# A change to a kernel

A Trainium2 kernel in raw Bass. Each change is traced through the code before it is run; then its result is given, and at the end why.

## The inputs

The reference program's inputs, by name, type and shape:

~~~text
x: float32 [2, 48, 48, 384]
L0_conv_in_proj_w: float32 [768, 384]
L0_conv_conv_w: float32 [768, 1, 3, 3]
L0_conv_conv_b: float32 [768]
L0_conv_x_proj_weight: float32 [4, 44, 192]
L0_conv_dt_projs_weight: float32 [4, 192, 12]
L0_conv_dt_projs_bias: float32 [4, 192]
L0_conv_A_logs: float32 [768, 16]
L0_conv_Ds: float32 [768]
L0_conv_out_norm_w: float32 [768]
L0_conv_out_norm_b: float32 [768]
L0_conv_out_proj_w: float32 [384, 768]
L1_conv_W_qkv: float32 [384, 1152]
L1_conv_gp_w: float32 [20, 384]
L1_conv_t_param: float32 [1]
L1_conv_W_proj: float32 [384, 384]
L3_conv_qkv_w: float32 [384, 1152]
L3_conv_qkv_b: float32 [1152]
L3_conv_proj_w: float32 [384, 384]
L3_conv_proj_b: float32 [384]
L3_conv_rel_pos_h: float32 [63, 64]
L3_conv_rel_pos_w: float32 [63, 64]
~~~

## The kernel

This version passes the check below. Parts that the changes do not touch are left out, as marked.

~~~python
import concourse.bass as bass
from concourse import mybir
from contextlib import ExitStack
F32 = mybir.dt.float32
BF16 = mybir.dt.bfloat16
ALU = mybir.AluOpType
ACT = mybir.ActivationFunctionType
AX = mybir.AxisListType
B, H, W, C = 2, 48, 48, 384
L = H * W
T = B * L
CT = C // 128
GN_GROUP = C // 32
CI = 2 * C
K = 4
D_IN = CI // K
NS = 16
R = 12
KINDS = 3
LEFT = D_IN - 128
NH1, D1, GP = 12, 32, 20
NH3, D3 = 6, 64
QT = L // 128
BY, BX = 8, 16
NBX = W // BX
HALF = H // BY // 2
# ... lines 27 to 32 stand in the diff
    def __enter__(self):
        self.stack.__enter__()
        return self
    def sb(self, name, shape, dt=F32):
        return self.stack.enter_context(self.nc.sbuf_tensor(f"{self.name}_{name}", shape, dt))
    def psum(self, name, shape, dt=F32):
        return self.stack.enter_context(self.nc.psum_tensor(f"{self.name}_{name}", shape, dt))
    def sem(self, name):
        s = self.nc.alloc_semaphore(f"{self.name}_{name}")
        self.sems.append(s)
        return s
    def __exit__(self, *a):
        self.stack.__exit__(*a)
        if a[0] is None:
            self.nc.clear_and_free_semaphores(self.sems)
            self.nc.all_engine_barrier()
def cols(ap, width):
    return ap.rearrange("p (n w) -> p n w", w=width)
def spans(total, width):
    return [(s, min(width, total - s)) for s in range(0, total, width)]
def to_channels(nc, x, xc, ident):
    with Phase(nc, "tc") as ph:
        tok = ph.sb("tok", [128, 2, C])
        idn = ph.sb("idn", [128, 128])
        xcm = ph.sb("xcm", [128, CT, T])
        ps = [ph.psum(f"ps{r}", [128, CT, 128]) for r in range(2)]
# ... lines 59 to 62 left out
        with nc.Block() as block:
            @block.sync
            def _(sp):
# ... lines 66 to 68 left out
                with sp.Fori(1, T // 256) as i:
# ... lines 70 to 72 left out
                sp.wait_ge(s_copied, T // 128)
# ... lines 74 to 76 left out
            def _(pe):
# ... lines 78 to 87 left out
                with pe.Fori(1, T // 256) as i:
# ... lines 89 to 91 left out
            def _(dve):
                with dve.Fori(0, T // 256) as i:
# ... lines 94 to 96 left out
def to_tokens(nc, xc, out, ident):
    with Phase(nc, "tt") as ph:
# ... lines 99 to 101 left out
        ps = [ph.psum(f"ps{r}", [128, CT, 128]) for r in range(2)]
        s_idn, s_turned, s_copied = (ph.sem(n) for n in ("idn", "turned", "copied"))
        s_chn = [ph.sem(f"chn{r}") for r in range(2)]
        s_out = [ph.sem(f"out{r}") for r in range(2)]
        xc_v = xc.rearrange("(t p) (n w) -> n p t w", p=128, w=128)
        out_v = out.rearrange("(n p) c -> n p c", p=128)
        with nc.Block() as block:
            @block.sync
            def _(sp):
# ... lines 111 to 113 left out
                with sp.Fori(1, T // 256) as i:
# ... lines 115 to 118 left out
            def _(pe):
# ... lines 120 to 129 left out
                with pe.Fori(1, T // 256) as i:
# ... lines 131 to 133 left out
            def _(dve):
                def copy(i, r, peeled):
                    dve.wait_ge(s_turned, 2 * i + r + 1)
                    if not peeled:
                        dve.wait_ge(s_out[r], 16 * i)
# ... lines 139 to 141 left out
                with dve.Fori(1, T // 256) as i:
# ... lines 143 to 145 left out
            def _(act):
                with act.Fori(0, T // 256) as i:
                    for r in range(2):
                        act.wait_ge(s_copied, 2 * i + r + 1)
                        act.dma_start(out_v[2 * i + r], tok[:, r, :]).then_inc(s_out[r], 16)
                for r in range(2):
                    act.wait_ge(s_out[r], 16 * (T // 256))
def rows_first(ap):
    return ap.rearrange("p (b y x) -> p y b x", b=NBX, y=BY)
def group_norm(nc, tag, xc, xn, gmat, blocks=False, eps=1e-5):
    NCH = 6
    NPIECE = L // BROW if blocks else 1
    with Phase(nc, f"gn{tag}") as ph:
# ... lines 159 to 169 left out
        ps = ph.psum("ps", [128, 2, CT, B])
        s_gm, s_mv, s_mean, s_spread, s_var, s_std, s_xn, s_out, s_link = (
# ... lines 172 to 175 left out
        with nc.Block() as block:
            @block.sync
            def _(sp):
# ... lines 179 to 181 left out
                for t in range(CT):
                    sp.wait_ge(s_xn, B * NPIECE * (t + 1))
                    sp.dma_start(xn_v[t], xo[:, t, :, :]).then_inc(s_out, 16)
                sp.wait_ge(s_out, 16 * CT)
            @block.vector
            def _(dve):
# ... lines 188 to 210 left out
                for t in range(CT):
                    for b in range(B):
                        for s, w in spans(L, L // NPIECE):
# ... lines 214 to 216 left out
                            dve.tensor_scalar(dst, src, mean[:, t, b:b + 1], rstd[:, t, b:b + 1],
                                              ALU.subtract, ALU.mult).then_inc(s_xn, 1)
# ... lines 219 to 248 left out
def conv_inputs(nc, xn, w_in, params, ident, u):
    PE_TAPS, V_TAPS = 3, 6
    with Phase(nc, "ci") as ph:
# ... lines 252 to 261 left out
        s_w, s_zero, s_projected, s_placed, s_diag, s_conv, s_taps, s_silu, s_out0, s_out1 = (
            ph.sem(n) for n in "w zero in pad diag conv taps u out0 out1".split())
        s_out = [s_out0, s_out1]
        s_x = [ph.sem(f"x{t}") for t in range(CT)]
        units = [(k, kind) for k in range(K) for kind in range(KINDS)]
        with nc.Block() as block:
            @block.sync
            def _(sp):
# ... lines 270 to 275 left out
                for n, (k, kind) in enumerate(units):
                    sp.wait_ge(s_silu, NC0 * (n + 1))
                    sp.dma_start(u[n], ut[:, n % 2, :]).then_inc(s_out[n % 2], 16)
                for r in range(2):
                    sp.wait_ge(s_out[r], 16 * len(units) // 2)
# ... lines 281 to 357 left out
            def _(act):
                act.wait_ge(s_zero, 1)
                act.wait_ge(s_w, 48)
                def place(n, chunks):
                    for c in chunks:
# ... lines 363 to 367 left out
                        act.activation(pad[:, n % 2, 8 * c + 1:8 * c + 9, 1:W + 1],
                                       pi[m % 2][:, :].rearrange("p (y x) -> p y x", x=W), ACT.Copy).then_inc(s_placed, 1)
                def finish(n, chunks):
                    k, kind = units[n]
                    if n >= 2:
                        act.wait_ge(s_out[n % 2], 16 * (n // 2))
# ... lines 374 to 385 left out
def scan_inputs(nc, u, w_x, w_dt, params, dt_out, du_out, b_out, c_out):
# ... lines 387 to 389 left out
    WC = 512
# ... lines 391 to 394 left out
    with Phase(nc, "si") as ph:
# ... lines 396 to 402 left out
        rest = ph.sb("rest", [96, 2, WC])
# ... lines 404 to 410 left out
        ps = ph.psum("ps", [128, 8, WC])
# ... lines 412 to 421 left out
        with nc.Block() as block:
# ... lines 423 to 452 left out
            def _(pe):
                pe.wait_ge(s_const, 48)
                def x_dbl(k):
                    pe.wait_ge(s_u[k % 2], 16 * (k // 2 + 1))
                    for c, (at, w) in enumerate(parts):
                        m = NP * k + c
                        if m >= RING:
                            pe.wait_ge(s_cd, m - RING + 1)
                            pe.wait_ge(s_part0, m - RING + 1)
                            pe.wait_ge(s_rest, m - RING + 1)
# ... lines 463 to 481 left out
            def _(act):
                act.wait_ge(s_const, 48)
                act.wait_ge(s_turn, 1)
                def rows(k):
# ... lines 486 to 489 left out
                    for c, (at, w) in enumerate(parts):
                        m = NP * k + c
                        act.wait_ge(s_xdbl, m + 1)
                        act.activation(bp[0][64:64 + HB, at:at + w], bank(c)[64:64 + HB, 0:w], ACT.Copy).then_inc(s_part0, 1)
                        act.activation(cd[0:D0 + ND, k % 2, at:at + w], bank(c)[0:D0 + ND, 0:w], ACT.Copy).then_inc(s_cd, 1)
                        act.wait_ge(s_rest, m + 1)
                        act.activation(bp[1][64:64 + HB, at:at + w], rest[64:64 + HB, c % 2, 0:w],
                                       ACT.Copy).then_inc(s_part1, 1)
# ... lines 498 to 521 left out
            def _(dve):
                def rows(k):
                    for c, (at, w) in enumerate(parts):
# ... lines 525 to 528 left out
                        dve.tensor_tensor(rest[64:64 + HB, c % 2, 0:w], bank(c)[64:64 + HB, 0:w],
                                          bp[0][64:64 + HB, at:at + w], ALU.subtract).then_inc(s_rest, 1)
                        dve.wait_ge(s_part1, m + 1)
                        dve.tensor_tensor(bp[2][64:64 + HB, at:at + w], rest[64:64 + HB, c % 2, 0:w],
                                          bp[1][64:64 + HB, at:at + w], ALU.subtract).then_inc(s_part2, 1)
# ... lines 534 to 558 left out
def selective_scan(nc, u, dt_in, du_in, b_in, c_in, params, sel, ident, y):
# ... lines 560 to 567 left out
    with Phase(nc, "ss") as ph:
# ... lines 569 to 579 left out
        ps = ph.psum("ps", [128, 8, 512])
# ... lines 581 to 583 left out
        s_pb, s_out = ([ph.sem(f"{n}{r}") for r in range(2)] for n in ("pb", "out"))
# ... lines 585 to 592 left out
        with nc.Block() as block:
            @block.sync
            def _(sp):
# ... lines 596 to 598 left out
                def rows(k):
# ... lines 600 to 611 left out
                def store(g):
                    sp.wait_ge(s_y_taken, g + 1)
                    j, h = g // TH, g % TH
                    sp.dma_start(y[j, :, HL * h:HL * (h + 1)], yt[:, g % 2, :]).then_inc(s_out[g % 2], 16)
# ... lines 616 to 640 left out
                for r in range(2):
                    sp.wait_ge(s_out[r], 16 * (len(thirds) // 2))
            @block.gpsimd
            def _(pool):
                pool.sem_inc(s_product, RING)
# ... lines 646 to 656 left out
            def _(pe):
                pe.sem_inc(s_gathered, RING)
# ... lines 659 to 704 left out
            def _(act):
# ... lines 706 to 708 left out
                act.activation(a_rate[:, :, :, :], a_exp[:, :, :, :], ACT.Copy, scale=-1.0).then_inc(s_rate, 1)
# ... lines 710 to 715 left out
                def take(g):
                    act.wait_ge(s_gathered, NS * (g + 1) + RING)
                    if g >= 2:
                        act.wait_ge(s_out[g % 2], 16 * (g // 2))
                    act.activation(yt[:, g % 2, :], y_ps, ACT.Copy).then_inc(s_y_taken, 1)
# ... lines 721 to 732 left out
            def _(dve):
                dve.sem_inc(s_drive, 1)
                dve.sem_inc(s_state, RING)
# ... lines 736 to 774 left out
def norm_project(nc, y, norm_w, norm_b, w_out, xc, out, eps=1e-5):
    NT = CI // 128
    with Phase(nc, "np") as ph:
# ... lines 778 to 792 left out
        (s_w, s_ones, s_turned, s_mean, s_centred, s_squared, s_var, s_std, s_rstd, s_scaled, s_affine, s_projected, s_sum, s_out) = (
            ph.sem(n) for n in "w ones turned mean yc sq var std rstd scaled yn o sum out".split())
        s_y_loaded = [ph.sem(f"y{r}") for r in range(2)]
        s_x = [ph.sem(f"x{b}") for b in range(B)]
        N = B * NC0
# ... lines 798 to 802 left out
        with nc.Block() as block:
            @block.sync
            def _(sp):
# ... lines 806 to 808 left out
                for b in range(B):
                    for j in range(NT):
# ... lines 811 to 813 left out
                        for lo, hi, tile, p0, _ in sources(j, b):
                            sp.dma_start(raw[lo:hi, n % 2, :], y[tile, p0:p0 + hi - lo, :]).then_inc(s_y_loaded[n % 2], 16)
                    sp.dma_start(x[:, b, :, :], xc_v[b]).then_inc(s_x[b], 16)
                for b in range(B):
                    sp.wait_ge(s_sum, CT * NC0 * (b + 1))
                    sp.dma_start(out_v[b], x[:, b, :, :]).then_inc(s_out, 16)
                sp.wait_ge(s_out, 16 * B)
# ... lines 821 to 830 left out
            def _(dve):
# ... lines 832 to 846 left out
                def center(m):
# ... lines 848 to 851 left out
                    for j in range(NT):
                        dve.tensor_tensor(yc[:, m % 3, j, :], yr[:, j, c * CH:(c + 1) * CH], pm[:, :],
                                          ALU.subtract).then_inc(s_centred, 1)
# ... lines 855 to 945 left out
WIN_C = 20
MAX_F32 = 3.4028234663852886e38
def box_similarity(nc, xc, xn, out, band, norm):
# ... lines 949 to 953 left out
    with Phase(nc, "box") as ph:
# ... lines 955 to 973 left out
        s_band, s_zero, s_padded, s_sum1, s_sum2, s_num, s_pe, s_div, s_link, s_pool = (
            ph.sem(n) for n in "band zero padded sum1 sum2 num pe div link pool".split())
        s_xin = [ph.sem(f"xin{r}") for r in range(2)]
        s_res = [ph.sem(f"res{r}") for r in range(2)]
        s_out = [ph.sem(f"out{r}") for r in range(2)]
# ... lines 979 to 981 left out
        with nc.Block() as block:
            @block.sync
            def _(sp):
# ... lines 985 to 992 left out
                for u, (b, t) in enumerate(units):
                    sp.wait_ge(s_done, NCH * (u + 1))
                    sp.dma_start(out_v[b, t], xres[:, u % 2, :]).then_inc(s_out[u % 2], 16)
                    if u + 2 < len(units):
                        sp.wait_ge(s_out[u % 2], 16 * (u // 2 + 1))
                        sp.dma_start(xres[:, u % 2, :], xc_v[units[u + 2][0], units[u + 2][1]])\
                          .then_inc(s_res[u % 2], 16)
                for r in range(2):
                    sp.wait_ge(s_out[r], 16 * (len(units) // 2))
# ... lines 1002 to 1019 left out
            def _(act):
# ... lines 1021 to 1028 left out
                for u, (b, t) in enumerate(units):
# ... lines 1030 to 1034 left out
                    act.activation(pad[:, u % 2, :, LO:LO + W], x, ACT.Copy).then_inc(s_padded, 1)
# ... lines 1036 to 1099 left out
SWP = 384
NCP = L // SWP
def pairs(eng, n, body, peel=False):
    if peel:
        for r in range(2):
            body(r, 0, r)
    with eng.Fori(1 if peel else 0, n // 2) as i:
        for r in range(2):
            body(2 * i + r, i, r)
def project_split(nc, tag, xn, w, scale, bias, parts, plain):
    with Phase(nc, f"ps{tag}") as ph:
# ... lines 1111 to 1116 left out
        rest = ph.sb("rest", [128, 2, SWP])
        ps = [ph.psum(f"ps{r}", [128, SWP]) for r in range(2)]
        s_aff, s_mm, s_y, s_p0, s_rest, s_p1, s_p2 = (
            ph.sem(n) for n in "affine matmul y part0 rest part1 part2".split())
# ... lines 1121 to 1128 left out
        with nc.Block() as block:
            @block.sync
            def _(sp):
# ... lines 1132 to 1137 left out
                def body(j, i, r):
                    if not (isinstance(j, int) and j == 0):
                        sp.wait_ge(s_mm, NB * j)
                        sp.dma_start(wt[:, 1 - r, :, :], w_v[j + 1]).then_inc(s_w[1 - r], 16)
                    for b in range(B):
                        sp.wait_ge(s_p2, NB * j + NCP * (b + 1))
                        sp.dma_start(plain_v[j // CT, j % CT, b], y[:, r, b, :]).then_inc(s_stored[r][b], 16)
                        for a in range(3):
                            sp.dma_start(parts_v[j // CT, j % CT, b, a], p[a][:, r, b, :]).then_inc(s_stored[r][b], 16)
# ... lines 1147 to 1152 left out
            def _(pe):
                for t in range(CT):
                    pe.wait_ge(s_x[t], 16)
                def body(j, i, r):
                    pe.wait_ge(s_w[r], 16 * i + 16)
                    for c in range(NB):
                        pe.wait_ge(s_y, NB * j + (c + 1))
                        for t in range(CT):
                            last = pe.matmul(ps[c % 2][:, :], wt[:, r, t, :], x[:, t, c * SWP:(c + 1) * SWP],
                                             start=t == 0, stop=t == CT - 1)
                        last.then_inc(s_mm, 1)
                pairs(pe, JOBS, body)
            @block.vector
            def _(dve):
                dve.sem_inc(s_y, 2)
                dve.wait_ge(s_aff, 32)
                def plain_chunk(j, i, r, c):
# ... lines 1170 to 1172 left out
                    dve.wait_ge(s_mm, NB * j + (c + 1))
                    dve.tensor_scalar(y[:, r, b, k * SWP:(k + 1) * SWP], ps[c % 2][:, :], cols(bi[:, :], 1)[:, j, :],
                                      cols(sc[:, :], 1)[:, j, :], ALU.add, ALU.mult).then_inc(s_y, 1)
                def rest_chunk(j, r, c):
                    b, k = c // NCP, c % NCP
                    dve.wait_ge(s_p0, NB * j + (c + 1))
                    if c >= 2 or not (isinstance(j, int) and j == 0):
                        dve.wait_ge(s_p2, NB * j + (c - 1))
                    dve.tensor_tensor(rest[:, c % 2, :], y[:, r, b, k * SWP:(k + 1) * SWP],
                                      p[0][:, r, b, k * SWP:(k + 1) * SWP], ALU.subtract).then_inc(s_rest, 1)
                def body(j, i, r):
                    plain_chunk(j, i, r, 0)
                    for c in range(NB):
                        if c + 1 < NB:
                            plain_chunk(j, i, r, c + 1)
                        rest_chunk(j, r, c)
                pairs(dve, JOBS, body, peel=True)
            @block.scalar
            def _(act):
                def body(j, i, r):
                    for c in range(NB):
                        b, k = c // NCP, c % NCP
                        part = slice(k * SWP, (k + 1) * SWP)
                        act.wait_ge(s_y, NB * j + (c + 3))
                        act.activation(p[0][:, r, b, part], y[:, r, b, part], ACT.Copy).then_inc(s_p0, 1)
                        act.wait_ge(s_rest, NB * j + (c + 1))
                        act.activation(p[1][:, r, b, part], rest[:, c % 2, :], ACT.Copy).then_inc(s_p1, 1)
                pairs(act, JOBS, body)
            @block.gpsimd
            def _(pool):
                def body(j, i, r):
                    for c in range(NB):
                        b, k = c // NCP, c % NCP
                        part = slice(k * SWP, (k + 1) * SWP)
                        pool.wait_ge(s_p1, NB * j + (c + 1))
                        pool.tensor_tensor(p[2][:, r, b, part], rest[:, c % 2, :], p[1][:, r, b, part],
                                           ALU.subtract).then_inc(s_p2, 1)
                pairs(pool, JOBS, body)
def tiles(eng, body, peel=False):
# ... lines 1212 to 1219 left out
def values(nc, tag, xn, w, bias, v, nh, dh):
    with Phase(nc, f"va{tag}") as ph:
# ... lines 1222 to 1226 left out
        ps = [ph.psum(f"ps{r}", [128, C]) for r in range(2)]
        s_w, s_xs, s_mm, s_vs = (ph.sem(n) for n in "w xs matmul vs".split())
        s_x = [ph.sem(f"x{b}") for b in range(B)]
        s_out = [ph.sem(f"out{r}") for r in range(2)]
        x_t = x[:, :, :].rearrange("p t (b n w) -> p t b n w", w=128, b=B)
        v_v = v.rearrange("(b h) p t d -> b t p h d", b=B)
        with nc.Block() as block:
            @block.sync
            def _(sp):
# ... lines 1236 to 1241 left out
                def body(b, i, r):
                    sp.wait_ge(s_vs, QT * b + 2 * i + (r + 3))
                    sp.dma_start(v_v[b, 2 * i + r], vs[:, r, :].rearrange("p (h d) -> p h d", d=dh))\
                      .then_inc(s_out[r], 16)
                tiles(sp, body)
                for r in range(2):
                    sp.wait_ge(s_out[r], 16 * (B * QT // 2))
            @block.gpsimd
            def _(pool):
                def body(b, i, r):
                    pool.wait_ge(s_x[b], 16)
                    pool.wait_ge(s_mm, QT * b + 2 * i + (r + 1))
                    pool.tensor_copy(xs[:, r, :, :], x_t[:, :, b, 2 * i + r, :]).then_inc(s_xs, 1)
                tiles(pool, body)
            @block.tensor
            def _(pe):
                pe.sem_inc(s_mm, 2)
                pe.wait_ge(s_w, 32)
                def body(b, i, r):
                    n = QT * b + 2 * i
                    pe.wait_ge(s_xs, n + (r + 1))
                    pe.wait_ge(s_vs, n + (r + 1))
                    for t in range(CT):
                        last = pe.matmul(ps[r][:, :], xs[:, r, t, :], wt[:, t, :], start=t == 0, stop=t == CT - 1)
                    last.then_inc(s_mm, 1)
                tiles(pe, body)
            @block.vector
            def _(dve):
                dve.sem_inc(s_vs, 2)
                dve.wait_ge(s_w, 32)
                def body(b, i, r):
                    dve.wait_ge(s_mm, QT * b + 2 * i + (r + 3))
                    if b or not isinstance(i, int):
                        dve.wait_ge(s_out[r], 16 * (QT // 2 * b + i))
                    dve.tensor_tensor(vs[:, r, :], ps[r][:, :], bi[:, :], ALU.add).then_inc(s_vs, 1)
                tiles(dve, body, peel=True)
def project_out(nc, tag, att, w, bias, xc, out, sums=None, inverse=None):
    with Phase(nc, f"po{tag}") as ph:
# ... lines 1280 to 1283 left out
        ps = [ph.psum(f"ps{r}", [128, SWP]) for r in range(2)]
        s_w, s_mm, s_sum, s_out = (ph.sem(n) for n in "w matmul sum out".split())
# ... lines 1286 to 1288 left out
        if sums is not None:
            nhb = sums.shape[0]
            rows = B * C // nhb
# ... lines 1292 to 1294 left out
            s_zin, s_zrec, s_zout, s_scaled = (ph.sem(n) for n in "zin zrec zout scaled".split())
# ... lines 1296 to 1298 left out
        with nc.Block() as block:
            @block.sync
            def _(sp):
# ... lines 1302 to 1311 left out
                for b in range(B):
                    sp.dma_start(a[:, :, b, :], att_v[b]).then_inc(s_a[b], 16)
                    if sums is not None:
                        for h in range(nhb // B):
                            at = h * rows
                            sp.dma_start(inv[at % 128:at % 128 + rows, at // 128, b, :],
                                         inverse[nhb // B * b + h].partition_broadcast(rows)).then_inc(s_inv[b], 16)
                    sp.dma_start(x[:, :, b, :], xc_v[b]).then_inc(s_x[b], 16)
                for b in range(B):
                    sp.wait_ge(s_sum, NB * (b + 1) + 2)
                    sp.dma_start(out_v[b], x[:, :, b, :]).then_inc(s_out, 16)
                sp.wait_ge(s_out, 16 * B)
# ... lines 1324 to 1329 left out
            def _(pe):
                pe.wait_ge(s_w, 32)
                def body(b, i, m):
                    if m == 0:
                        pe.wait_ge(s_a[b], 16)
                        if sums is not None:
                            pe.wait_ge(s_scaled, CT * (b + 1))
                    o = m % CT
                    pe.wait_ge(s_sum, NB * b + 2 * CT * i + (m + 1))
                    for t in range(CT):
                        last = pe.matmul(ps[m % 2][:, :], wt[:, t, o * 128:(o + 1) * 128],
                                         cols(a[:, t, b, :], SWP)[:, 2 * i + m // CT, :],
                                         start=t == 0, stop=t == CT - 1)
                    last.then_inc(s_mm, 1)
                chunks(pe, body)
            @block.vector
            def _(dve):
                dve.sem_inc(s_sum, 2)
# ... lines 1348 to 1357 left out
                def body(b, i, m):
                    if m == 0:
                        dve.wait_ge(s_x[b], 16)
                    o = m % CT
                    xo = cols(x[:, o, b, :], SWP)[:, 2 * i + m // CT, :]
                    new = ps[m % 2][:, :]
                    pieces = [(xo, new)]
                    if sums is not None:
                        old = xo.rearrange("p (y b x) -> p y b x", b=NBX, y=BY)
                        pieces = [(old[:, :, k], rows_first(new)[:, :, k]) for k in range(NBX)]
                    dve.wait_ge(s_mm, NB * b + 2 * CT * i + (m + 1))
                    for old, new in pieces:
                        last = dve.scalar_tensor_tensor(old, new, bi[:, o:o + 1], old, ALU.add, ALU.add)
                    last.then_inc(s_sum, 1)
                chunks(dve, body)
def group_weights(nc, q, gpd, t_param, parts, ident):
    HP = NH1 * GP // 2
    TG = 4 * GP
    N = B * QT
    with Phase(nc, "gw") as ph:
        gp = ph.sb("gp", [128, CT, TG])
        idn = ph.sb("idn", [128, 128])
        qs = ph.sb("qs", [128, 2, CT, 128])
# ... lines 1381 to 1388 left out
        rest = ph.sb("rest", [HP, 2, 128])
        p = [ph.sb(f"p{a}", [HP, 2, T], BF16) for a in range(3)]
        ps = [ph.psum(f"ps{r}", [128, NH1, GP]) for r in range(2)]
        pt = [ph.psum(f"pt{r}", [128, 2, 128]) for r in range(2)]
        (s_c, s_t, s_tlink, s_tact, s_log, s_top, s_d, s_e, s_s, s_rs, s_g, s_turn, s_p0, s_rest, s_p1, s_p2) = (
            ph.sem(n) for n in ("const t tlink tact logits top d exp sum rsum g turned part0 rest part1 "
                                "part2").split())
        s_q = [ph.sem(f"q{r}") for r in range(2)]
        s_out = ph.sem("out")
        q_v = q.rearrange("(b c p) (t w) -> b t p c w", b=B, p=128, w=128)
        out_v = parts.rearrange("a (b f p) n -> a f p b n", b=B, f=2)
        def at(a, n):
            return p[a][:, :, :].rearrange("p f (n w) -> p f n w", w=128)[:, :, n, :]
        def staggered(eng, front, back):
            front(0, 0, 0)
            with eng.Fori(0, N // 2 - 1) as i:
# ... lines 1405 to 1408 left out
            front(N - 1, N // 2 - 1, 1)
            back(N - 2, N // 2 - 1, 0)
            back(N - 1, N // 2 - 1, 1)
        with nc.Block() as block:
            @block.sync
            def _(sp):
# ... lines 1415 to 1417 left out
                def body(n, i, r):
                    sp.wait_ge(s_log, n + 1)
                    sp.dma_start(qs[:, r, :, :], q_v[n // QT, n % QT]).then_inc(s_q[r], 16)
                pairs(sp, N, body)
                sp.wait_ge(s_p2, N + 1)
                for a in range(3):
                    for f in range(2):
                        sp.dma_start(out_v[a, f], p[a][:, f, :].rearrange("p (b n) -> p b n", b=B)).then_inc(s_out, 16)
                sp.wait_ge(s_out, 96)
            @block.tensor
            def _(pe):
                pe.sem_inc(s_log, 2)
                pe.wait_ge(s_c, 48)
                def logits(n, i, r):
                    pe.wait_ge(s_q[r], 16 * i + 16)
                    pe.wait_ge(s_d, n + 1)
                    for c in range(CT):
                        last = pe.matmul(ps[r][:, 4 * c:4 * c + 4, :], qs[:, r, c, :], gp[:, c, :],
                                         start=True, stop=True, skip_group_check=True)
                    last.then_inc(s_log, 1)
                def turn(n, i, r):
                    pe.wait_ge(s_g, n + 1)
                    pe.wait_ge(s_rest, n + 1)
# ... lines 1441 to 1446 left out
            def _(dve):
                chain = [0]
                dve.sem_inc(s_d, 2)
                dve.sem_inc(s_rest, 2)
# ... lines 1451 to 1462 left out
                def front(n, i, r):
# ... lines 1464 to 1466 left out
                    dve.tensor_tensor(d[:, r, :, :], ps[r][:, :, :],
                                      top[:, r, :].unsqueeze(2).to_broadcast([128, NH1, GP]),
                                      ALU.subtract).then_inc(s_d, 1)
                def back(n, i, r):
# ... lines 1471 to 1477 left out
                    dve.wait_ge(s_p0, n + 1)
                    dve.wait_ge(s_p2, n + 1)
                    dve.tensor_tensor(rest[:, :, :], pt[r][0:HP, :, :], at(0, n), ALU.subtract).then_inc(s_rest, 1)
                staggered(dve, front, back)
            @block.scalar
            def _(act):
                act.wait_ge(s_c, 48)
                act.activation(mt[:, :], tv[:, :], ACT.Abs).then_inc(s_tact, 1)
                act.wait_ge(s_tact, 1)
                act.activation(et[:, :], mt[:, :], ACT.Exp, scale=-1.0).then_inc(s_tact, 1)
                act.wait_ge(s_tact, 2)
                act.activation(lt[:, :], et[:, :], ACT.Ln, bias=1.0).then_inc(s_tact, 1)
                act.wait_ge(s_t, 1)
                def front(n, i, r):
                    act.wait_ge(s_d, n + 3)
                    act.activation(e[:, r, :, :], d[:, r, :, :], ACT.Exp, scale=rt[:, :]).then_inc(s_e, 1)
                def back(n, i, r):
                    act.wait_ge(s_turn, n + 1)
                    act.activation(at(0, n), pt[r][0:HP, :, :], ACT.Copy).then_inc(s_p0, 1)
                    act.wait_ge(s_rest, n + 3)
                    act.activation(at(1, n), rest[:, :, :], ACT.Copy).then_inc(s_p1, 1)
                staggered(act, front, back)
            @block.gpsimd
            def _(pool):
                pool.sem_inc(s_p2, 1)
                def body(n, i, r):
                    pool.wait_ge(s_p1, n + 1)
# ... lines 1505 to 1523 stand in the diff
            if m < NC // 2:
                return rows_first(p[r][a][:, 0, m * BROW:(m + 1) * BROW])
            c = m - NC // 2
            return by_column(p[r][a][:, 1, :])[:, c // 2, 8 * (c % 2):8 * (c % 2) + 8]
        def of(ap, m):
            return ap.rearrange("p k (b x) -> p k b x", b=NBX) if m < NC // 2 else \
                ap.rearrange("p k (r y) -> p k r y", y=BY)
# ... lines 1531 to 1605 stand in the diff
def in_heads(eng, n, first, step, last):
    def step_at(i, u, rolled):
        s = 3 * i + u
        step(Head(s + 1, (u + 1) % 3, i + (u + 1) // 3), Head(s, u, i), rolled)
    first(Head(0, 0, 0))
    rounds = (n - 1) // 3
    with eng.Fori(0, rounds) as i:
        for u in range(3):
            step_at(i, u, True)
    for u in range(n - 1 - 3 * rounds):
        step_at(rounds, u, False)
    last(Head(n - 1, (n - 1) % 3, (n - 1) // 3))
def gated_attention(nc, nhb, dh, loads, score_sets, gate, v_dram, att_out, bias_dram, identb):
    SW = 464
    chunks = spans(L, SW)
    NC = len(chunks)
    AHEAD = 6
    CHUNKS = QT * NC
    G = 128 // dh
    OW = L // G
# ... lines 1626 to 1631 left out
    with Phase(nc, "at1") as ph:
# ... lines 1633 to 1648 left out
        rest = ph.sb("rest", [128, QT])
# ... lines 1650 to 1657 left out
        ps = ph.psum("ps", [128, 8, 512])
        (s_const, s_scored, s_max_taken, s_exped, s_diff, s_ediff, s_link, s_sum, s_log, s_bias_parts, s_turn, s_turned, s_bias_out,
         s_bias_row, s_keys_scored, s_gate, s_keys_exped, s_weighted, s_values, s_output, s_output_taken, s_stored, s_dsum, s_drec, s_output_stored, s_bias_stored, s_id,
         s_warm, s_begun, s_zero) = (ph.sem(n) for n in (
             "const scoresA maxed exped diff ediff link zsum lnz bparts turn turned biasout "
             "brow scoresB gate expB weighted vscaled outprod osb stored dsum drec ofree bfree id "
             "warm begun zero").split())
# ... lines 1665 to 1673 left out
        def steps(eng, run, sums=nothing, logs=nothing, turn=nothing, flush=nothing, begin=nothing,
# ... lines 1675 to 1696 left out
            def head(n):
                return Head(n, n % 3, n // 3)
            step(head(0), None, None)
            step(head(1), head(0), None)
            for n in range(2, nhb):
                step(head(n), head(n - 1), head(n - 2))
            step(None, head(nhb - 1), head(nhb - 2))
            step(None, None, head(nhb - 1))
        with nc.Block() as block:
            @block.sync
            def _(sp):
                sp.sem_inc(s_output_stored, 1)
                sp.sem_inc(s_bias_stored, 1)
# ... lines 1710 to 1716 left out
                def bias_row(h):
# ... lines 1718 to 1720 left out
                    sp.sem_inc(s_bias_stored, 1)
# ... lines 1722 to 1724 left out
                def store(h):
# ... lines 1726 to 1731 left out
                    sp.sem_inc(s_output_stored, 1)
# ... lines 1733 to 1735 left out
                def step(one, two, more):
                    bias_row(one)
                    store(two)
                    if more:
# ... lines 1740 to 1748 left out
            def _(pe):
                pe.sem_inc(s_output, WB)
# ... lines 1751 to 1755 left out
                def begin(h):
                    if h:
                        pe.wait_ge(s_ops[h.buf], 16 * n_loads * h.turn + 16 * n_loads)
                        pe.sem_inc(s_begun, 1)
# ... lines 1760 to 1816 left out
            def _(act):
                act.sem_inc(s_exped, NA)
                act.sem_inc(s_keys_exped, NB)
                act.sem_inc(s_warm, 1)
# ... lines 1821 to 1843 left out
                def turn(one, h):
                    act.wait_ge(s_turn, one.n + 1)
                    act.wait_ge(s_bias_stored, one.n + 1)
                    act.activation(bturned[:, :], tps, ACT.Copy).then_inc(s_turned, 1)
                steps(act, run, sums=sums, logs=logs, turn=turn)
            @block.vector
            def _(dve):
                dve.sem_inc(s_weighted, 4)
                dve.sem_inc(s_output_taken, 1)
# ... lines 1853 to 1898 left out
                def sums(one):
# ... lines 1900 to 1902 left out
                    dve.tensor_tensor(diff[:, :, :], nm[:, :].unsqueeze(2).to_broadcast([128, QT, NC]),
                                      nmax[:, :, :], ALU.subtract).then_inc(s_diff, 1)
# ... lines 1905 to 1907 left out
                def logs(one):
# ... lines 1909 to 1913 left out
                    dve.tensor_tensor(bparts[:, 2 * QT:3 * QT], rest[:, :], bparts[:, 1 * QT:2 * QT],
                                      ALU.subtract).then_inc(s_bias_parts, 1)
# ... lines 1916 to 1923 left out
def relative_attention(nc, nhb, dh, q, k, plain_q, plain_k, rel_w, rel_h, v_dram, att_out, sum_out, bias_dram, ind, ind_a, identb):
    SW = 384
    QC = 768
    NQ = L // QC
    TQ = QC // 128
# ... lines 1929 to 1938 left out
    VAR = 2 * NBX
# ... lines 1940 to 1946 left out
    with Phase(nc, "at3") as ph:
# ... lines 1948 to 1953 left out
        rel = ph.sb("rel", [REL + 3, 2, VAR, QC], BF16)
# ... lines 1955 to 1962 left out
        rest = ph.sb("rest", [128, TQ])
# ... lines 1964 to 1967 left out
        ps = ph.psum("ps", [128, 8, 512])
# ... lines 1969 to 1979 left out
        with nc.Block() as block:
            @block.sync
            def _(sp):
                sp.dma_start(idb[:, :], identb).then_inc(s_const, 16)
                sp.dma_start(indt[:, :], ind).then_inc(s_const, 16)
                for r in range(2):
                    sp.dma_start(kx[XH:XR, r, :], ind_a[0:2 * BY, :]).then_inc(s_const, 16)
                    sp.dma_start(ky[YW:NY, r, :], ind_a[2 * BY:, :]).then_inc(s_const, 16)
# ... lines 1988 to 1999 left out
                def load_scores(u):
# ... lines 2001 to 2012 left out
                    sp.dma_start(ys[YR:YR + dh - NR, r, :, :], again(q1[NR:dh], NBX)).then_inc(s_a[r], 16)
                    sp.dma_start(ys[YQ:YQ + dh, r, :, :], again(q0, NBX)).then_inc(s_a[r], 16)
                    sp.dma_start(ys[YW:NY, r, :, :], rel_w[h, :, 0:2 * BX, part].rearrange("b y n -> y b n")).then_inc(s_a[r], 16)
# ... lines 2016 to 2084 left out
            def _(pe):
# ... lines 2086 to 2123 left out
                def keys(u, m):
                    h, c = units[u]
                    r, rk, b = u % 2, h % 2, QT * u + m
                    for sub in range(NSUB):
                        rows = slice(sub * dh, (sub + 1) * dh)
# ... lines 2129 to 2179 left out
            def _(act):
# ... lines 2181 to 2189 left out
                def take(u):
# ... lines 2191 to 2193 left out
                    act.activation(osb[:, u % 2, :], bank(O_BANK + u % 2), ACT.Copy).then_inc(s_output_taken, 1)
                def take_sums(u):
# ... lines 2196 to 2198 left out
                    act.activation(zsb[:, u % 2, :], ps[:, A_BANK + 1, 0:ZW], ACT.Copy).then_inc(s_zsb, 1)
# ... lines 2200 to 2209 left out
            def _(dve):
# ... lines 2211 to 2219 left out
                def bias(u):
# ... lines 2221 to 2228 left out
                    link(3, dve.tensor_tensor(rest[:, :], nm[:, :], bparts[:, 0 * TQ:1 * TQ], ALU.subtract))
                    link(4, dve.tensor_copy(bparts[:, 1 * TQ:2 * TQ], rest[:, :]))
                    dve.tensor_tensor(bparts[:, 2 * TQ:3 * TQ], rest[:, :], bparts[:, 1 * TQ:2 * TQ],
                                      ALU.subtract).then_inc(s_bias_parts, 1)
# ... lines 2233 to 2260 left out
def network(nc, a, out):
    def dram(name, shape, dt=F32):
        return nc.dram_tensor(name, shape, dt).ap()
    def pieces(src, order, n):
        return [(src, p, n, n * i) for i, p in enumerate(order)]
    x0, x1, x2, x3, x4, xn = (dram(n, [C, T]) for n in "x0 x1 x2 x3 x4 xn".split())
    split = dram("split", [3, 2 * B * C, L], BF16)
    q, k = split[:, 0:B * C, :], split[:, B * C:, :]
# ... lines 2269 to 2283 left out
    project_split(nc, "1", xn, a["w_qkv1"], a["scale1"], a["bias1"], split, plain)
    values(nc, "1", xn, a["w_qkv1"], a["zeros"], v1, NH1, D1)
# ... lines 2286 to 2292 left out
    project_out(nc, "1", attended, a["w_proj1"], a["zeros"], x1, x2)
    group_norm(nc, "2", x2, xn, a["group_mean"])
    box_similarity(nc, x2, xn, x3, a["band"], a["window"])
    v3 = dram("v3", [B * NH3, 128, QT, D3])
    rel_w, rel_h = dram("rel_w", [B * NH3, NBX, REL_W, L], BF16), dram("rel_h", [B * NH3, 2, REL_H, L], BF16)
    sums, inverse = dram("sums", [B * NH3, L]), dram("inverse", [B * NH3, L])
    turned3 = dram("turned3", [3 * (QT // 3), 128], BF16)
    group_norm(nc, "3", x3, xn, a["group_mean"], blocks=True)
    project_split(nc, "3", xn, a["w_qkv3"], a["scale3"], a["bias3"], split, plain)
    values(nc, "3", xn, a["w_qkv3"], a["bias_v3"], v3, NH3, D3)
    relative(nc, plain[0:B * C, :], a["rel_table"], rel_w, rel_h)
    relative_attention(nc, B * NH3, D3, q, k, plain[0:B * C, :], plain[B * C:, :], rel_w, rel_h, v3, attended, sums, turned3, a["indicator"],
# ... lines 2305 to 2307 left out
def layouts(inputs):
    import numpy as np
    bfloat16 = mybir.dt.np(BF16)
    f = np.float32
    i = {n: np.asarray(z) for n, z in inputs.items()}
    a = dict(x=i["x"].reshape(T, C))
    group = np.arange(C) // GN_GROUP
    a["group_mean"] = (group[:, None] == group[None]).astype(f) / GN_GROUP
    a["ident"] = np.eye(128, dtype=f)
    a["ident_b"] = a["ident"].astype(bfloat16)
    a["zeros"] = np.zeros(C, f)
    chan = np.arange(C)
    lo = WIN_C // 2
    a["band"] = ((chan[:, None] >= chan[None] - lo) & (chan[:, None] < chan[None] - lo + WIN_C)).astype(f)
    count = np.array([sum(0 <= w + s < W for s in range(-(WIN_W // 2), WIN_W // 2 + 1)) for w in range(W)], f)
    a["window"] = np.tile(count, 8)
    a["w_in"] = i["L0_conv_in_proj_w"].reshape(K, D_IN, CT, 128).transpose(3, 0, 2, 1)
    par = np.concatenate([i["L0_conv_conv_w"].reshape(CI, 9), i["L0_conv_conv_b"][:, None], i["L0_conv_Ds"][:, None],
                          i["L0_conv_dt_projs_bias"].reshape(CI, 1), i["L0_conv_A_logs"]], 1).reshape(K, D_IN, NPAR)
    a["params0"] = np.stack([par[:, :128], np.concatenate([par[:, 128:], par[:, 128:]], 1)], 2).transpose(1, 0, 2, 3)
    kinds = [[(0, slice(0, 128), slice(0, 128))], [(1, slice(0, 128), slice(0, 128))],
             [(0, slice(0, LEFT), slice(128, D_IN)), (1, slice(LEFT, 128), slice(128, D_IN))]]
    w_x = np.zeros((K, 128, KINDS, 96), f)
    w_dt = np.zeros((K, B * R, KINDS, 128), f)
    one_hot = np.zeros((3, B, NS, KINDS, NS, 128), f)
    xw, dw = i["L0_conv_x_proj_weight"].transpose(0, 2, 1), i["L0_conv_dt_projs_weight"].transpose(0, 2, 1)
    for t, parts in enumerate(kinds):
        for b, to, of in parts:
            w_x[:, to, t, NS * b:NS * (b + 1)] = xw[:, of, R + NS:]
            w_x[:, to, t, B * NS + R * b:B * NS + R * (b + 1)] = xw[:, of, :R]
            w_x[:, to, t, 64 + NS * b:64 + NS * (b + 1)] = xw[:, of, R:R + NS]
            w_dt[:, R * b:R * (b + 1), t, to] = dw[:, :, of]
# ... lines 2340 to 2343 left out
    def by_tiles(z):
        z = z.reshape(K, D_IN, -1)
        return np.stack([z[k, :128] for k in range(K)] + [np.concatenate([z[k, 128:], z[k + 1, 128:]])
                                                          for k in range(0, K, 2)], 1)
    a["norm_w"] = by_tiles(i["L0_conv_out_norm_w"])[:, :, 0]
    a["norm_b"] = by_tiles(i["L0_conv_out_norm_b"])[:, :, 0]
    a["w_out"] = by_tiles(i["L0_conv_out_proj_w"].T)
    def affine(scale):
        s = np.ones((128, 2 * CT), f)
        s[:, CT:] = scale
        return s
    a["w_qkv1"], a["w_proj1"], a["t_param"] = i["L1_conv_W_qkv"], i["L1_conv_W_proj"], i["L1_conv_t_param"]
    a["scale1"], a["bias1"] = affine(D1 ** -0.5), np.zeros((128, 2 * CT), f)
    gp = i["L1_conv_gp_w"].reshape(NH1, GP, D1)
    a["gaussians"] = np.zeros((128, CT, 4 * GP), f)
    for h in range(NH1):
        r = h % 4
        a["gaussians"][D1 * r:D1 * (r + 1), h // 4, GP * r:GP * (r + 1)] = gp[h].T
    a["w_qkv3"], a["w_proj3"], a["bias_proj3"] = i["L3_conv_qkv_w"], i["L3_conv_proj_w"], i["L3_conv_proj_b"]
    a["scale3"] = affine(D3 ** -0.5)
# ... lines 2364 to 2370 stand in the diff
    n = HALF * BY
    for part in range(3):
        indicator[BX * part:BX * (part + 1)] = column == np.arange(BX)[:, None]
        indicator[REL_W + n * part:REL_W + n * (part + 1)] = row % n == np.arange(n)[:, None]
    a["indicator"] = indicator.astype(bfloat16)
    in_row, in_column = row % BY == np.arange(BY)[:, None], column == np.arange(BX)[:, None]
    a["indicator_a"] = np.concatenate([in_row, in_row, in_column, in_column]).astype(bfloat16)
    return {n: np.ascontiguousarray(z) for n, z in a.items()}
def kernel(**inputs):
    import numpy as np
    import concourse.bacc as bacc
    from concourse.bass_utils import run_bass_kernel_spmd
    nc = bacc.Bacc("TRN2", target_bir_lowering=False, num_devices=1)
    arrays = {f"in_{n}": z for n, z in layouts(inputs).items()}
    args = {n[3:]: nc.dram_tensor(n, z.shape, mybir.dt.from_np(z.dtype), kind="ExternalInput").ap()
            for n, z in arrays.items()}
    out = nc.dram_tensor("out", (T, C), F32, kind="ExternalOutput").ap()
    network(nc, args, out)
    r = run_bass_kernel_spmd(nc, [arrays], core_ids=[0])
    return r.results[0]["out"].reshape(B, H, W, C)
~~~

## The check

Each version is built for the chip and then run in the instruction-level simulator with its race detector on. The run must end, and the outputs must be finite and agree with the reference within bounds. A version can fail by a data race, a semaphore race, a deadlock, NaN or inf, wrong values, a read of memory that it has not written, or a refusal by the build. The simulator fills memory that was never written with NaN and refuses most reads of bytes that still belong to an earlier tile.

## Change 1, to the kernel above

~~~diff
--- before.py
+++ after.py
@@ -27,6 +27,7 @@
 BROW = NBX * 128
 REL_W, REL_H = 3 * BX, 3 * HALF * BY
 REL = REL_W + REL_H
+REL_COLS = 2 * H - 1 + D3 - H
 class Phase:
     def __init__(self, nc, name):
         self.nc, self.name, self.stack, self.sems = nc, name, ExitStack(), []
@@ -1505,19 +1506,19 @@
                     pool.tensor_tensor(at(2, n), rest[:, :, :], at(1, n), ALU.subtract).then_inc(s_p2, 1)
                 pairs(pool, N, body)
 def relative(nc, q, relw, rel_w, rel_h):
-    N = B * NH3
+    HEADS = 128 // D3
+    N = B * NH3 // HEADS
     with Phase(nc, "re") as ph:
-        rel = ph.sb("rel", [D3, 2, 2 * H - 1])
-        qs = ph.sb("qs", [D3, 2, L])
-        p = [[ph.sb(f"p{a}{r}", [H, 2, L], BF16) for a in range(3)] for r in range(2)]
-        rest = ph.sb("rest", [H, 2, 8, H])
-        ps = [ph.psum(f"ps{r}", [H, 8, H]) for r in range(2)]
+        rel = ph.sb("rel", [128, 2, HEADS, REL_COLS])
+        qs = ph.sb("qs", [128, 2, L])
+        p = [[ph.sb(f"p{a}{r}", [128, 2, L], BF16) for a in range(3)] for r in range(2)]
+        rest = ph.sb("rest", [128, 2, 8, H])
+        ps = [ph.psum(f"ps{r}", [128, 8, H]) for r in range(2)]
         s_rel, s_mm, s_p0, s_rest, s_p1, s_p2 = (ph.sem(n) for n in "rel matmul part0 rest part1 part2".split())
-        s_begun = ph.sem("begun")
         s_q = [ph.sem(f"q{r}") for r in range(2)]
         s_out = [ph.sem(f"out{r}") for r in range(2)]
         NC = 12
-        STORES = 3 * (NBX + 2)
+        STORES = 3 * HEADS * (NBX + 2)
         def by_column(ap):
             return ap.rearrange("p (r b y x) -> p b x r y", b=NBX, y=BY, x=BX)
         def at(r, a, m):
@@ -1531,75 +1532,82 @@
         with nc.Block() as block:
             @block.sync
             def _(sp):
-                sp.dma_start(rel[:, :, :], relw).then_inc(s_rel, 16)
-                q_v = q.rearrange("(h d) n -> h d n", d=D3)
+                sp.dma_start(rel[:, :, :, :], relw).then_inc(s_rel, 16)
+                q_v = q.rearrange("(h p) n -> h p n", p=128)
                 for r in range(2):
                     sp.dma_start(qs[:, r, :], q_v[r]).then_inc(s_q[r], 16)
-                def body(h, i, r, more=True):
-                    sp.wait_ge(s_p2, NC * h + NC)
-                    for a in range(3):
-                        for bx in range(NBX):
-                            sp.dma_start(rel_w[h, bx, BX * a:BX * (a + 1), :], p[r][a][BX * bx:BX * (bx + 1), 1, :])\
-                              .then_inc(s_out[r], 16)
-                        for half in range(2):
-                            n = HALF * BY
-                            sp.dma_start(rel_h[h, half, n * a:n * (a + 1), :], p[r][a][n * half:n * (half + 1), 0, :])\
-                              .then_inc(s_out[r], 16)
-                    if more:
+                for h in range(N):
+                    r = h % 2
+                    if h + 2 < N:
+                        sp.wait_ge(s_mm, NC * (h + 1))
                         sp.dma_start(qs[:, r, :], q_v[h + 2]).then_inc(s_q[r], 16)
-                pairs(sp, N - 2, body)
-                for r in range(2):
-                    body(N - 2 + r, N // 2 - 1, r, False)
+                    for s in range(2):
+                        sp.wait_ge(s_p2, NC * h + NC // 2 * (s + 1))
+                        for a in range(3):
+                            for g in range(HEADS):
+                                head, lo = HEADS * h + g, D3 * g
+                                if s == 0:
+                                    n = HALF * BY
+                                    for half in range(2):
+                                        sp.dma_start(rel_h[head, half, n * a:n * (a + 1), :],
+                                                     p[r][a][lo + n * half:lo + n * (half + 1), 0, :]).then_inc(s_out[r], 16)
+                                else:
+                                    for bx in range(NBX):
+                                        sp.dma_start(rel_w[head, bx, BX * a:BX * (a + 1), :],
+                                                     p[r][a][lo + BX * bx:lo + BX * (bx + 1), 1, :]).then_inc(s_out[r], 16)
                 for r in range(2):
                     sp.wait_ge(s_out[r], 16 * STORES * (N // 2))
             @block.tensor
             def _(pe):
                 pe.wait_ge(s_rel, 16)
-                def body(h, i, r):
-                    pe.wait_ge(s_q[r], 16 * i + 16)
+                for h in range(N):
+                    r = h % 2
+                    pe.wait_ge(s_q[r], 16 * (h // 2) + 16)
                     for m in range(NC):
-                        s = m // (NC // 2)
-                        pe.wait_ge(s_rest, NC * h + (m + 1))
-                        pe.sem_inc(s_begun, 1)
+                        s, n = m // (NC // 2), NC * h + m
+                        if n >= 2:
+                            pe.wait_ge(s_rest, n - 1)
                         for k in range(8):
                             pos = 8 * (m % (NC // 2)) + k
                             at_q = rows_first(qs[:, r, m * BROW:(m + 1) * BROW])[:, k] if s == 0 else \
                                 by_column(qs[:, r, :])[:, pos // BX, pos % BX]
-                            last = pe.matmul(of(ps[m % 2][:, :, :], m)[:, k], rel[:, s, H - 1 - pos:2 * H - 1 - pos], at_q,
+                            last = pe.matmul(of(ps[m % 2][:, :, :], m)[:, k], rel[:, s, :, H - 1 - pos:H - 1 - pos + D3], at_q,
                                              start=True, stop=True, skip_group_check=True)
                         last.then_inc(s_mm, 1)
-                pairs(pe, N, body)
             @block.scalar
             def _(act):
-                def body(h, i, r):
-                    if not (isinstance(i, int) and i == 0):
-                        act.wait_ge(s_out[r], 16 * STORES * i)
+                for h in range(N):
+                    r = h % 2
+                    if h >= 2:
+                        act.wait_ge(s_out[r], 16 * STORES * (h // 2))
                     for m in range(NC):
-                        act.wait_ge(s_mm, NC * h + (m + 1))
+                        act.wait_ge(s_mm, NC * h + m + 1)
                         act.activation(at(r, 0, m), of(ps[m % 2][:, :, :], m), ACT.Copy).then_inc(s_p0, 1)
-                        act.wait_ge(s_rest, NC * h + (m + 3))
-                        act.activation(at(r, 1, m), of(rest[:, m % 2, :, :], m),
-                                       ACT.Copy).then_inc(s_p1, 1)
-                pairs(act, N, body, peel=True)
             @block.vector
             def _(dve):
-                dve.sem_inc(s_rest, 2)
-                def body(h, i, r):
-                    for m in range(NC):
-                        dve.wait_ge(s_p0, NC * h + (m + 1))
-                        if m >= 2 or not (isinstance(i, int) and i == 0 and r == 0):
-                            dve.wait_ge(s_p2, NC * h + (m - 1))
-                        dve.tensor_tensor(of(rest[:, m % 2, :, :], m), of(ps[m % 2][:, :, :], m),
-                                          at(r, 0, m), ALU.subtract).then_inc(s_rest, 1)
-                pairs(dve, N, body, peel=True)
+                def split(n):
+                    h, m = n // NC, n % NC
+                    dve.wait_ge(s_p0, n + 1)
+                    if n >= 2:
+                        dve.wait_ge(s_p2, n - 1)
+                    dve.tensor_tensor(of(rest[:, m % 2, :, :], m), of(ps[m % 2][:, :, :], m),
+                                      at(h % 2, 0, m), ALU.subtract).then_inc(s_rest, 1)
+                def middle(n):
+                    h, m = n // NC, n % NC
+                    dve.wait_ge(s_rest, n + 1)
+                    dve.tensor_copy(at(h % 2, 1, m), of(rest[:, m % 2, :, :], m)).then_inc(s_p1, 1)
+                split(0)
+                for n in range(1, N * NC):
+                    split(n)
+                    middle(n - 1)
+                middle(N * NC - 1)
             @block.gpsimd
             def _(pool):
-                def body(h, i, r):
+                for h in range(N):
                     for m in range(NC):
-                        pool.wait_ge(s_p1, NC * h + (m + 1))
-                        pool.tensor_tensor(at(r, 2, m), of(rest[:, m % 2, :, :], m), at(r, 1, m),
+                        pool.wait_ge(s_p1, NC * h + m + 1)
+                        pool.tensor_tensor(at(h % 2, 2, m), of(rest[:, m % 2, :, :], m), at(h % 2, 1, m),
                                            ALU.subtract).then_inc(s_p2, 1)
-                pairs(pool, N, body)
 class Head:
     def __init__(self, n, buf, turn):
         self.n, self.buf, self.turn = n, buf, turn
@@ -2364,7 +2372,10 @@
     a["bias3"] = i["L3_conv_qkv_b"][:2 * C].reshape(2 * CT, 128).T
     a["bias_v3"] = i["L3_conv_qkv_b"][2 * C:]
     rows = np.minimum(2 * H - 2 - np.arange(2 * H - 1), i["L3_conv_rel_pos_h"].shape[0] - 1)
-    a["rel_table"] = np.stack([i["L3_conv_rel_pos_h"][rows].T, i["L3_conv_rel_pos_w"][rows].T], 1)
+    a["rel_table"] = np.zeros((128, 2, 128 // D3, REL_COLS), f)
+    for r in range(128 // D3):
+        for s, table in enumerate((i["L3_conv_rel_pos_h"], i["L3_conv_rel_pos_w"])):
+            a["rel_table"][D3 * r:D3 * (r + 1), s, r, :2 * H - 1] = table[rows].T
     indicator = np.ones((REL + 3, L), f)
     token = np.arange(L)
     row, column = token // BROW * BY + token % 128 // BX, token % BX
~~~

### Trace

1. The diff, hunk by hunk.
 - Constants: `REL_COLS = 2*48 - 1 + 64 - 48` = 111.
 - `relative` set-up: `HEADS` = 2, N = 12//2 = 6. `rel` is [128,2,2,111]; `qs`, the six `p`, `rest` and both `ps` grow to 128 partitions. `s_begun` goes and `STORES` = 3·2·5 = 30.
 - sync: static loop over h, loads gated by `s_mm`, stores split by s.
 - tensor: static loop, two-dimensional weight columns, no initial credit on `s_rest`.
 - scalar: only part 0. vector: `split` and `middle`, the latter a new `tensor_copy` that increments `s_p1`. gpsimd: static loop.
 - `layouts`: `rel_table` becomes block diagonal, [128,2,2,111].

2. Space and shapes. Per partition: `rel` 1776 B, `qs` 18432 B, `p` 6·9216 = 55296 B, `rest` 3072 B. That is 78576 B, far below the limit. Each `ps` holds 8·48·4 = 1536 B, unchanged per partition, and each matmul writes 192 B of it.

3. Does the weight slice stay inside its row? `rel[:, s, :, H - 1 - pos:H - 1 - pos + D3]`: pos 0 gives 47:111, pos 47 gives 0:64. The upper end equals `REL_COLS`. There are 2·64 = 128 columns, the array's full width, and the output names 128 partitions. The new form is a stationary operand with two free dims (step 111, count 2; step 1, count 64). The Trainium skill describes operands as a start and step/count pairs for later dims, so the encoding has room; whether the builder has its own rank check is not printed. The contraction is over 128 partitions on both sides.

4. Moving and output shapes. For m<6, `rows_first(...)[:, k]` is [128,3,16] and `of(ps, m)[:, k]` is [128,3,16]. For m≥6, `by_column(qs)[:, pos // BX, pos % BX]` is [128,6,8] and the output is [128,6,8]. At m=11, k=7, pos = 8·5+7 = 47. Every one of the 384 columns is written on all 128 partitions, so nothing unwritten is read by scalar or vector.

5. Values. Output row 64g+j is the sum over all 128 partitions of `rel[:, s, g, 47-pos+j]` times q. The table is filled only at rows `D3 * r:D3 * (r + 1)` for index r, from `np.zeros`, so the other head contributes zero. For j<48 the column is at most 94, inside the 95 filled columns, as before. Rows j=48..63 are finite filler. s=0 is the h table and s=1 the w table, the old `stack` order. `q` has 768 rows, giving six blocks of 128, so block h holds heads 2h and 2h+1, matching `head, lo = HEADS * h + g, D3 * g`.

6. Stores. With n = 3·8 = 24, halves take lo..lo+23 and lo+24..lo+47; `bx` takes 16 rows each up to lo+47. Filler rows are never stored. s=0 goes to `rel_h` from index 0 and s=1 to `rel_w` from index 1, as in the removed lines. Counts per h: 3·2·2 = 12 plus 3·2·3 = 18, total 30 = `STORES`. The last head is 2·5+1 = 11, in bounds.

7. PSUM reuse. Parity m%2 equals n%2 because NC is even. n=0 and 1 do not wait; n=2 waits `s_rest` ≥ 1, n=37 waits 36, n=71 waits 70. Each means split(n-2) has finished reading `ps[n % 2]`. Can scalar's read of that bank still run? split(n-2) itself waited for `s_p0` ≥ n-1, so it has ended. The old count with two credits was n+1-2, the same threshold.
 Scalar on n+1 and vector on n use different `ps` tensors. If the two shared a bank, the tensor writes to one beside reads of the other would already collide in the old code, whose ps bytes were laid out the same way.

8. The `rest` ring. split(n) writes `rest[:, n % 2]` after `s_p2` ≥ n-1, so the gpsimd read of n-2 is over. Is middle(n-2) over? gpsimd needs `s_p1` ≥ n-1 before that subtraction, and that increment is middle(n-2)'s own. middle(n) waits `s_rest` ≥ n+1, so the same-engine read after write has the semaphore that the skill's vector page requires.

9. Could the software pipeline on vector lock? Order is split 0, split 1, middle 0, split 2, middle 1. split(1) needs `s_p0` ≥ 2, hence matmul 1, which has no wait on `s_rest`. split(2) needs `s_p2` ≥ 1, supplied through middle(0), issued earlier; matmul 2 needs split(0). At the end split(71) needs `s_p2` ≥ 70, from middle(69), issued just before it. middle(71) follows. No cycle.

10. The new `tensor_copy`. The source is fp32 [128,8,3,16] or [128,8,6,8]; the destination `at(h % 2, 1, m)` has the same shape, bf16 in SBUF. It has three free dims, the rank split already uses for its part-0 input. The rounding replaces a scalar copy; the remainder is taken against the actual part 1, so the split stays consistent.

11. Reuse of `p`. Scalar waits for `s_out[r]` ≥ 480 at h=2 and 3, and 960 at h=4 and 5: all stores of h-2 on that slot. Can later stores fill the count? Stores of h need `s_p2` from h, which follow that very wait. Part 1 follows through `s_p0` in split, and part 2 through `s_p1`. The wait removed from scalar for `s_rest` guarded its part-1 copy, which has moved to vector with its own wait.

12. Early stores. After `s_p2` ≥ 12h+6, chunks 0..5 are complete in all three parts, since p2 follows p1, which follows split, which follows p0. They fill index 0. Later chunks write only index 1, disjoint bytes. The second wait, 12h+12, covers index 1.

13. Query loads. `sp.wait_ge(s_mm, NC * (h + 1))` precedes the load into `qs[:, r]`, so all matmuls of h have read it. Tensor waits 16, 32, 48 on `s_q[r]`; load h+2 is issued after h was consumed, so no two loads on one semaphore are in flight. Sync at h=2 waits `s_mm` ≥ 36: this needs q2, issued at h=0, and scalar's `s_out[0]` ≥ 480, issued at h=0. At h=3, 48 needs q3 and the stores of h=1, both issued. At h=4 and 5 no load is made. The final wait is 16·30·3 = 1440 per slot, met exactly.

14. Removed `s_begun`: no removed or printed line waits on it. Its loss leaves the waits directly before the matmul, the form `values` has.

15. Weighing. Nothing followed reached a failure. The riskiest new access is the 128-column, two-dim stationary slice, closed by `REL_COLS` = 111 and the full load `sp.dma_start(rel[:, :, :, :], relw)`. The remaining doubt is an unprinted builder rule on its rank. The forecast is a pass.

Verdict before the run: it passes the check (chance of passing: 88 in 100).

### Result

The version was refused by the build.

~~~text
AssertionError: matmul: the stationary operand (lhsT) lowers to [[444, 128], [111, 2], [1, 64]], which must be a [K, M] pattern with exactly one free dimension (got 3 dims including the partition dim); slice or rearrange lhsT so its free dims merge (the compiler back end: "RHS AP can only have one free dimension")
  line 2399, in kernel: network(nc, args, out)
  line 2311, in network: relative(nc, plain[0:B * C, :], a["rel_table"], rel_w, rel_h)
  line 1560, in relative: @block.tensor
  line 1574, in _: last = pe.matmul(of(ps[m % 2][:, :, :], m)[:, k], rel[:, s, :, H - 1 - pos:H - 1 - pos + D3], at_q,
~~~

## Trying a fix

The message refuses the stationary operand of `pe.matmul` in `relative`: `[444, 128]` is 128 partitions of 2·2·111 elements, `[111, 2]` the heads, `[1, 64]` a window. The change set this off with `rel[:, s, :, H - 1 - pos:H - 1 - pos + D3]`: 111 is not 64, so the two dims cannot merge. Step 3 left that rule open.

A repair needs 128 evenly spaced columns, with the heads still 64 apart for the stores. One packed table cannot serve all starts 0..47, because head 0 needs columns up to 94 while head 1 begins at 64. For 16 starts, 15 + 47 = 62 stays below 64, so three tables suffice. Two 64-column matmuls would also do, but would give up the joint matmul.

~~~diff
--- before.py
+++ after.py
@@ -28,5 +28,5 @@
 REL_W, REL_H = 3 * BX, 3 * HALF * BY
 REL = REL_W + REL_H
-REL_COLS = 2 * H - 1 + D3 - H
+REL_COLS = 128 + BX - 1
 class Phase:
     def __init__(self, nc, name):
@@ -1510,5 +1510,5 @@
     N = B * NH3 // HEADS
     with Phase(nc, "re") as ph:
-        rel = ph.sb("rel", [128, 2, HEADS, REL_COLS])
+        rel = ph.sb("rel", [128, 2, NBX, REL_COLS])
         qs = ph.sb("qs", [128, 2, L])
         p = [[ph.sb(f"p{a}{r}", [128, 2, L], BF16) for a in range(3)] for r in range(2)]
@@ -1572,5 +1572,6 @@
                             at_q = rows_first(qs[:, r, m * BROW:(m + 1) * BROW])[:, k] if s == 0 else \
                                 by_column(qs[:, r, :])[:, pos // BX, pos % BX]
-                            last = pe.matmul(of(ps[m % 2][:, :, :], m)[:, k], rel[:, s, :, H - 1 - pos:H - 1 - pos + D3], at_q,
+                            v, lo = (H - 1 - pos) // BX, (H - 1 - pos) % BX
+                            last = pe.matmul(of(ps[m % 2][:, :, :], m)[:, k], rel[:, s, v, lo:lo + 128], at_q,
                                              start=True, stop=True, skip_group_check=True)
                         last.then_inc(s_mm, 1)
@@ -2373,8 +2374,9 @@
     a["bias_v3"] = i["L3_conv_qkv_b"][2 * C:]
     rows = np.minimum(2 * H - 2 - np.arange(2 * H - 1), i["L3_conv_rel_pos_h"].shape[0] - 1)
-    a["rel_table"] = np.zeros((128, 2, 128 // D3, REL_COLS), f)
+    a["rel_table"] = np.zeros((128, 2, NBX, REL_COLS), f)
     for r in range(128 // D3):
         for s, table in enumerate((i["L3_conv_rel_pos_h"], i["L3_conv_rel_pos_w"])):
-            a["rel_table"][D3 * r:D3 * (r + 1), s, r, :2 * H - 1] = table[rows].T
+            for v in range(NBX):
+                a["rel_table"][D3 * r:D3 * (r + 1), s, v, D3 * r:D3 * (r + 1) - 1] = table[rows].T[:, BX * v:BX * v + D3 - 1]
     indicator = np.ones((REL + 3, L), f)
     token = np.arange(L)
~~~

The slice becomes 128 adjacent columns, one free dim, ending at most at 15 + 128 = 143 = `REL_COLS`. Table v holds source columns 16v to 16v + 62, at most 94. Thus output row 64g + j, j below 48, reads source column 47 - pos + j of head g, and zeros meet the other head. `rel` grows to 3432 bytes per partition, 80232 in all. Waits are untouched. A later refusal hidden by this one remains the main risk. Chance of passing: 88 in 100.

The patched version passed the check.

The passing run confirms that the builder takes the new slice and that the values agree with the reference; the patched version was not run on a chip. The patch cures the fault for the check and keeps the joint matmul, at 1656 more bytes per partition for overlapping tables. "A repair needs 128 evenly spaced columns, with the heads still 64 apart" is too strict: stores use 48 rows per head, and could be rewritten for another spacing.

## Why change 1 failed

The message supplies the rule: `lhsT` must be a [K, M] pattern with exactly one free dimension. Two free dims, each of count above 1, merge into one only when the outer step equals the inner step times the inner count. Before the change, `rel[:, s, H - 1 - pos:2 * H - 1 - pos]` on a tile with no head dim left one contiguous run of 48 columns, so the rule was met.

On a chip. The build refuses this version, so no program exists and nothing reaches a chip.

The trace in hindsight. Step 3 went wrong. It found the exact pattern, "step 111, count 2; step 1, count 64", and then let it through because the encoding "has room". Room in a general operand encoding says nothing about what the matmul builder accepts for `lhsT`. Its count of 128 columns was right but does not bear on the rank, which it left to an unprinted check. Step 15 repeated that doubt and still weighed it lightly; it called the slice "closed by `REL_COLS` = 111", which settles only its bound.

The printed code offered a warning. The old slice of `rel`, and `wt[:, r, t, :]`, `xs[:, r, t, :]` and `qs[:, r, c, :]` elsewhere, each keep one free dim, while the moving operand `at_q` keeps two in both of its forms. The new slice was the first stationary operand among the printed matmuls to break that.

To carry over. When a change alters the slice that a matmul takes as its stationary operand, write that slice as step and count pairs and check that its free dims of count above 1 merge into one, each outer step equal to inner step times inner count.
